# A change to a kernel

A Trainium2 kernel in Tile. Each change is traced through the code before it is run; then its result is given, and at the end why.

## The inputs

From the reference program:

~~~python
kernel_name = 'mk_adaln_d2_jaxref_r8_197e6f'
~~~

The reference program's inputs, by name, type and shape:

~~~text
L0_attn_x: float32 [16, 256, 128]
L0_attn_Wqkv: float32 [128, 384]
L0_attn_bqkv: float32 [384]
L0_attn_Wout: float32 [128, 128]
L0_attn_bout: float32 [128]
L0_attn_rel_emb: float32 [511, 8]
L0_ffn_router_w: float32 [128, 16]
L0_ffn_router_b: float32 [16]
L0_ffn_gate_up_proj: float32 [16, 128, 256]
L0_ffn_gate_up_bias: float32 [16, 256]
L0_ffn_down_proj: float32 [16, 128, 128]
L0_ffn_down_bias: float32 [16, 128]
L0_c: float32 [16, 128]
L0_wmod: float32 [128, 768]
L1_attn_Wk: float32 [128, 1024]
L1_attn_Wv: float32 [128, 1024]
L1_attn_Wo: float32 [1024, 128]
L1_attn_gate: float32 [16, 2]
L1_attn_freqs: float32 [16, 64]
L1_ffn_W_r: float32 [128, 128]
L1_ffn_W_k: float32 [128, 128]
L1_ffn_W_v: float32 [128, 128]
L1_ffn_mu_r: float32 [128]
L1_ffn_mu_k: float32 [128]
L1_c: float32 [16, 128]
L1_wmod: float32 [128, 768]
~~~

## The kernel

This version passes the check below. Parts that the changes do not touch are left out, as marked.

~~~python
import math
from contextlib import ExitStack
import concourse.bass as bass
import concourse.tile as tile
from concourse import mybir
from concourse.bass import ts
from concourse.masks import make_identity
from concourse._compat import with_exitstack
F32 = mybir.dt.float32
# ... lines 10 to 22 stand in the diff
GONE = -3.0e38
HD = 1024
NJ = HD // P
PHASE = 10.0
ROUND = 12582912.0
TWO_PI = 2.0 * math.pi
TWO_PI_IN = 6.283185
PI_IN = 3.1415925
TWO_PI_HI = 6.28125
TWO_PI_LO = TWO_PI - TWO_PI_HI
@with_exitstack
def tile_adaln_two_layers(ctx: ExitStack, tc: tile.TileContext, a: dict, out: bass.AP):
# ... lines 35 to 74 stand in the diff
        t = sp.tile(shape, F32, tag=name, name=name)
        nc.sync.dma_start(t, src)
        return t
    cT = [load_setup("cT0", [P, B], a["c0T"])]
    wmod = [load_setup("wmod0", [P, 6 * D], a["wmod0"])]
    cT.append(load_setup("cT1", [P, B], a["c1T"]))
    wmod.append(load_setup("wmod1", [P, 6 * D], a["wmod1"]))
    x = []
    for b in range(B):
        t = const.tile([P, NIT, D], F32, tag=f"x{b}", name=f"x{b}")
        x.append(t)
    def load_x(b):
# ... lines 87 to 113 stand in the diff
        nc.sync.dma_start(gates[i * 64 : (i + 1) * 64], by_parity[i].partition_broadcast(64))
    wr_now = load("wr_now", [P, D], a["WrT"])
    wk_now = load("wk_now", [P, D], a["WkT"])
    w_v = load("w_v", [P, D], a["WvT"])
    mu_r = load("mu_r", [P, 1], a["mu_r"])
    mu_k = load("mu_k", [P, 1], a["mu_k"])
    def gated(dst, src, tag):
        shape = list(dst.shape)
        sign = sp.tile(shape, F32, tag=f"{tag}_sign", name=f"{tag}_sign")
        nc.vector.tensor_scalar(sign, src, 0.0, 2.0, ALU.is_ge, ALU.mult)
        size = sp.tile(shape, F32, tag=f"{tag}_size", name=f"{tag}_size")
        nc.vector.scalar_tensor_tensor(size, sign, 1.0, src, ALU.subtract, ALU.mult)
        nc.vector.tensor_scalar(size, size, 0.25, None, ALU.max)
        nc.vector.scalar_tensor_tensor(dst, sign, 1.0, size, ALU.subtract, ALU.mult)
    mod, rows = [], []
    for n in range(2):
        sig = sp.tile([P, B], F32, tag=f"silu_sig{n}", name=f"silu_sig{n}")
        nc.scalar.activation(sig, cT[n], AF.Sigmoid)
        sc = sp.tile([P, B], F32, tag=f"silu{n}", name=f"silu{n}")
        nc.vector.tensor_mul(sc, cT[n], sig)
        pm = ps_m.tile([P, 6, B], F32, tag="m", name=f"pmod{n}")
        for k in range(6):
            nc.tensor.matmul(pm[:, k, :], wmod[n][:, ts(k, D)], sc, start=True, stop=True)
        m = const.tile([P, 6, B], F32, tag=f"mod{n}", name=f"mod{n}")
        nc.vector.tensor_copy(m, pm)
        for k in (1, 4):
            nc.vector.tensor_scalar(m[:, k, :], m[:, k, :], 1.0, None, ALU.add)
        mod.append(m)
        pg = ps_m.tile([B, 2, D], F32, tag="m", name=f"pgate{n}")
        for i, k in enumerate((2, 5)):
            nc.tensor.matmul(pg[:, i, :], sc, wmod[n][:, ts(k, D)], start=True, stop=True)
        g = const.tile([B, 2, D], F32, tag=f"gate_rows{n}", name=f"gate_rows{n}")
        gated(g, pg, f"gr{n}")
        rows.append(g)
    gaT1 = const.tile([P, B], F32, tag="gaT1", name="gaT1")
# ... lines 149 to 155 stand in the diff
            for q in range(4):
                pb = ps_s.tile([P, 4, D], F32, tag="s", name=f"p_{tag}_{q}")
                for k in range(4):
                    nc.tensor.matmul(pb[:, k, :], pick[:, 4 * q + k, :], rows[n][:, i, :], start=True, stop=True)
# ... lines 160 to 165 stand in the diff
        for i in range(NIT):
            nc.vector.bn_stats(stats[:, i, :], x[b][:, i, :])
            nc.vector.bn_aggr(mv[:, i, :], stats[:, i, :])
        rstd = small.tile([P, NIT], F32, tag="rstd", name=f"rstd_{tag}_{b}")
        nc.gpsimd.tensor_scalar(rstd, mv[:, :, 1], EPS, None, ALU.add)
        nc.gpsimd.tensor_tensor(rstd, rstd, neg_half, ALU.pow)
        hn = small.tile([P, NIT, D], F32, tag="hn", name=f"hn_{tag}_{b}")
        for i in range(NIT):
            nc.vector.tensor_scalar(
                hn[:, i, :], x[b][:, i, :], mv[:, i, 0:1], rstd[:, i : i + 1], ALU.subtract, ALU.mult
            )
        pt = ps_m.tile([P, NIT, P], F32, tag="m", name=f"pln_{tag}_{b}")
        for i in range(NIT):
            nc.tensor.transpose(pt[:, i, :], hn[:, i, :], ident)
        nc.scalar.activation(
            dst,
            pt.rearrange("p i t -> p (i t)"),
            AF.Identity,
            bias=mod[n][:, shift, b : b + 1],
            scale=mod[n][:, scale, b : b + 1],
# ... lines 186 to 191 stand in the diff
            lg = logit[c]
            shape = [P, 4, NE]
            def tl(nm):
                return small.tile(shape, F32, tag=f"rt_{nm}", name=f"rt_{nm}_{c}")
            def wide(t):
# ... lines 197 to 202 stand in the diff
                at = tl("at")
                nc.vector.tensor_tensor(at, left, wide(most), ALU.is_equal)
                nc.vector.tensor_tensor(at, at, ramp.unsqueeze(1).to_broadcast(shape), ALU.mult)
                first = small.tile([P, 4], F32, tag="rt_first", name=f"rt_first_{c}_{k}")
                nc.vector.tensor_reduce(first, at, AX.X, ALU.max)
                nc.vector.tensor_tensor(at, at, wide(first), ALU.is_equal)
# ... lines 209 to 214 stand in the diff
            nc.vector.tensor_tensor(e, lg, wide(top), ALU.subtract)
            nc.scalar.activation(e, e, AF.Exp)
            nc.vector.tensor_tensor(e, e, chosen, ALU.mult)
            total = small.tile([P, 4], F32, tag="rt_total", name=f"rt_total_{c}")
# ... lines 219 to 345 stand in the diff
                psc = ps_m.tile([NE, 4, P], F32, tag="m", name=f"psc_{c}")
                for i in range(4):
                    nc.tensor.transpose(psc[:, i, :], score[c][:, i, :], ident)
                scT = mp.tile([NE, 4, P], F32, tag="scT", name=f"scT_{c}")
                nc.vector.tensor_copy(scT, psc)
                pb = ps_m.tile([P, 4, D], F32, tag="m", name=f"pbias_{c}")
                for i in range(4):
                    nc.tensor.matmul(pb[:, i, :], scT[:, i, :], b_dn, start=True, stop=True)
                acc = mp.tile([P, 4, D], F32, tag="acc", name=f"acc_{c}")
                nc.vector.tensor_copy(acc, pb)
                h2 = hT2[c].rearrange("p k t -> p (k t)")
                prev = None
                def down(e, act):
                    pd = ps_t.tile([P, 4, D], F32, tag="t", name=f"pd_{c}_{e}")
                    for i in range(4):
                        nc.tensor.matmul(pd[:, i, :], act[:, ts(i, P)], w_dn[:, e, :], start=True, stop=True)
                    for i in range(4):
                        nc.vector.scalar_tensor_tensor(
                            acc[:, i, :], pd[:, i, :], score[c][:, i, e : e + 1], acc[:, i, :], ALU.mult, ALU.add
                        )
                for e in range(NE):
                    pg = ps_s.tile([P, 512], F32, tag="s", name=f"pg_{c}_{e}")
                    nc.tensor.matmul(pg, w_gu[:, e, 0 : 2 * D : 2], h2, start=True, stop=True)
                    pu = ps_s.tile([P, 512], F32, tag="s", name=f"pup_{c}_{e}")
                    nc.tensor.matmul(pu, w_gu[:, e, 1 : 2 * D : 2], h2, start=True, stop=True)
                    g = mp3.tile([P, 512], F32, tag="g", name=f"g_{c}_{e}")
                    nc.vector.tensor_scalar(g, pg, b_gu[:, 0, e : e + 1], LIMIT, ALU.add, ALU.min)
                    u = mp3.tile([P, 512], F32, tag="u", name=f"u_{c}_{e}")
                    nc.scalar.activation(u, pu, AF.Identity, bias=b_gu[:, 1, e : e + 1])
                    sg = mp3.tile([P, 512], F32, tag="sg", name=f"sg_{c}_{e}")
                    nc.scalar.activation(sg, g, AF.Sigmoid, scale=ALPHA)
                    nc.gpsimd.tensor_scalar(u, u, LIMIT, -LIMIT, ALU.min, ALU.max)
                    nc.gpsimd.tensor_tensor(sg, g, sg, ALU.mult)
                    act = mp3.tile([P, 512], F32, tag="act", name=f"act_{c}_{e}")
                    nc.vector.scalar_tensor_tensor(act, u, 1.0, sg, ALU.add, ALU.mult)
                    if prev is not None:
                        down(*prev)
                    prev = (e, act)
                down(*prev)
                for k in range(2):
                    b = 2 * c + k
                    part = acc[:, 2 * k : 2 * k + 2, :]
                    nc.gpsimd.tensor_tensor(
                        part, part, gb0[:, b, :].unsqueeze(1).to_broadcast([P, NIT, D]), ALU.mult
# ... lines 390 to 396 stand in the diff
    before = []
    for nm, w, mu in (("r", wr_now, mu_r), ("k", wk_now, mu_k)):
        rest = const.tile([P, 1], F32, tag=f"rest_{nm}", name=f"rest_{nm}")
        nc.vector.tensor_scalar(rest, mu, -1.0, 1.0, ALU.mult, ALU.add)
        t = const.tile([P, D], F32, tag=f"w{nm}_before", name=f"w{nm}_before")
        nc.vector.tensor_scalar(t, w, rest, None, ALU.mult)
# ... lines 403 to 409 stand in the diff
        for h in range(2):
            theta = sp.tile([P, 4, T], F32, tag="theta", name=f"theta{h}")
            for k in range(4):
                nc.vector.tensor_scalar(theta[:, k, :], times, freqs[:, 4 * h + k : 4 * h + k + 1], None, ALU.mult)
            turns = sp.tile([P, 4, T], F32, tag="turns", name=f"turns{h}")
            nc.vector.tensor_scalar(turns, theta, 1.0 / TWO_PI, ROUND, ALU.mult, ALU.add)
            nc.vector.tensor_scalar(turns, turns, ROUND, None, ALU.subtract)
            for part in (TWO_PI_HI, TWO_PI_LO):
                nc.vector.scalar_tensor_tensor(theta, turns, -part, theta, ALU.mult, ALU.add)
            nc.vector.tensor_scalar(theta, theta, PI_IN, -PI_IN, ALU.min, ALU.max)
            nc.scalar.activation(rotor[:, 4 * h : 4 * h + 4, 1, :], theta, AF.Sin)
            nc.scalar.activation(turns, theta, AF.Abs)
            nc.scalar.activation(rotor[:, 4 * h : 4 * h + 4, 0, :], turns, AF.Sin, bias=half_pi, scale=-1.0)
    with tc.tile_pool(name="holo", bufs=2) as hp, tc.tile_pool(name="holo1", bufs=1) as hp1:
        phasor = []
        for i in range(2):
            t = hp1.tile([P, 2, 2, T + 1], F32, tag=f"phasor{i}", name=f"phasor{i}")
            nc.gpsimd.memset(t[:, :, :, 0:1], 0.0)
            phasor.append(t)
        def tokens(c):
            hT = hp.tile([P, 2, T], F32, tag="hT3", name=f"hT3_{c}")
            for k in range(2):
                modulated(2 * c + k, 1, 0, 1, hT[:, k, :], "a1")
            return hT
# ... lines 434 to 436 left out
        def out_project(j, m_pos, m_assoc, po):
            for i, (w, m) in enumerate(((w_pos, m_pos), (w_assoc, m_assoc))):
                for k in range(2):
                    nc.tensor.matmul(
                        po,
# ... lines 442 to 444 left out
                        stop=(j == NJ - 1 and i == 1 and k == 1),
                    )
        def holo_end(c, po):
            o = hp.tile([P, 2, T], F32, tag="oT3", name=f"oT3_{c}")
            for k in range(2):
                b = 2 * c + k
                nc.scalar.activation(o[:, k, :], po[:, ts(k, T)], AF.Identity, scale=gaT1[:, b : b + 1])
            pt = ps_m.tile([P, 2, NIT, D], F32, tag="m", name=f"pho_{c}")
            for k in range(2):
                for i in range(NIT):
                    nc.tensor.transpose(pt[:, k, i, :], o[:, k, ts(i, P)], ident)
            for k in range(2):
                b = 2 * c + k
                for i in range(NIT):
                    nc.vector.scalar_tensor_tensor(
                        x[b][:, i, :], pt[:, k, i, :], inv_sqrt_t[:, i : i + 1], x[b][:, i, :], ALU.mult, ALU.add
                    )
        for c in range(NCH):
            hT = nxt.rearrange("p k t -> p (k t)")
            po = ps_t.tile([P, 2 * T], F32, tag="t", name=f"pout_{c}")
            for j in range(NJ):
                pk = ps_s.tile([P, 2 * T], F32, tag="s", name=f"pk1_{c}_{j}")
                nc.tensor.matmul(pk, w_k1[:, ts(j, P)], hT, start=True, stop=True)
                pv = ps_s.tile([P, 2 * T], F32, tag="s", name=f"pv1_{c}_{j}")
                nc.tensor.matmul(pv, w_v1[:, ts(j, P)], hT, start=True, stop=True)
                turn = hp.tile([P, 2, T], F32, tag="turn", name=f"turn_{c}_{j}")
# ... lines 471 to 487 left out
                ):
                    bound = hp.tile(both, F32, tag=f"bound_{nm}", name=f"bound_{nm}_{c}_{j}")
                    nc.gpsimd.tensor_tensor(bound, v2, bind, ALU.mult)
                    mem = hp.tile(both, F32, tag=f"mem_{nm}", name=f"mem_{nm}_{c}_{j}")
                    nc.vector.tensor_tensor_scan(
                        mem.rearrange("p s k t -> p (s k t)"),
                        keep.rearrange("p s t -> p (s t)"),
                        bound.rearrange("p s k t -> p (s k t)"),
                        0.0,
                        ALU.mult,
                        ALU.add,
                    )
                    nc.vector.tensor_tensor(mem, mem, probe, ALU.mult)
                    res.append(mem)
                if pend is not None:
                    out_project(*pend)
                    if pend[0] == NJ - 1:
                        holo_end(c - 1, pend[3])
                pend = (j, res[0], res[1], po)
# ... lines 507 to 510 left out
    with tc.tile_pool(name="mix", bufs=2) as xp, tc.tile_pool(name="mix1", bufs=1) as xp1:
        shifted = []
        for i in range(2):
            t = xp1.tile([P, 2, T + 1], F32, tag=f"shifted{i}", name=f"shifted{i}")
            nc.gpsimd.memset(t[:, :, 0:1], 0.0)
            shifted.append(t)
        for c in range(NCH):
            hz = shifted[c % 2]
            for k in range(2):
                modulated(2 * c + k, 1, 3, 4, hz[:, k, 1:], "f1")
            pk = ps_s.tile([P, 2, T], F32, tag="s", name=f"pk2_{c}")
            nc.tensor.matmul(pk, wk_now, hz[:, :, 1:], start=True, stop=False)
            nc.tensor.matmul(pk, wk_before, hz[:, :, 0:T], start=False, stop=True)
            pr = ps_t.tile([P, 2, NIT, D], F32, tag="t", name=f"pr2_{c}")
# ... lines 525 to 531 left out
            nc.scalar.activation(ka, pk, AF.Relu)
            nc.gpsimd.tensor_tensor(ka, ka, ka, ALU.mult)
            r = xp.tile([P, 2, NIT, D], F32, tag="r", name=f"r_{c}")
            nc.scalar.activation(r, pr, AF.Sigmoid)
            pv = ps_m.tile([P, 2, NIT, D], F32, tag="m", name=f"pv2_{c}")
            for k in range(2):
                for i in range(NIT):
                    nc.tensor.matmul(pv[:, k, i, :], ka[:, k, ts(i, P)], w_v, start=True, stop=True)
            y = xp.tile([P, 2, NIT, D], F32, tag="y2", name=f"y2_{c}")
            nc.vector.tensor_tensor(y, pv, r, ALU.mult)
            for k in range(2):
                b = 2 * c + k
                nc.gpsimd.tensor_tensor(
                    y[:, k], y[:, k], gb1[:, b, :].unsqueeze(1).to_broadcast([P, NIT, D]), ALU.mult
                )
                nc.vector.tensor_tensor(y[:, k], y[:, k], x[b], ALU.add)
                nc.sync.dma_start(out[b].rearrange("(i p) d -> p i d", p=P), y[:, k])
def _layout(inputs):
# ... lines 550 to 580 stand in the diff
        "wmod1": g["L1_wmod"],
        "freqs": g["L1_attn_freqs"].reshape(NJ, P).T,
        "gate_up": g["L0_ffn_gate_up_proj"],
        "gate_up_b": g["L0_ffn_gate_up_bias"].reshape(NE, D, 2).transpose(1, 2, 0),
        "down": g["L0_ffn_down_proj"],
        "down_b": g["L0_ffn_down_bias"],
        "Wk": g["L1_attn_Wk"],
        "Wv": g["L1_attn_Wv"],
        "Wo": g["L1_attn_Wo"],
        "gate": g["L1_attn_gate"],
        "WrT": g["L1_ffn_W_r"].T,
        "WkT": g["L1_ffn_W_k"].T,
        "WvT": g["L1_ffn_W_v"].T,
        "mu_r": g["L1_ffn_mu_r"][:, None],
        "mu_k": g["L1_ffn_mu_k"][:, None],
    }
    return {k: np.ascontiguousarray(v) for k, v in a.items()}
def kernel(**inputs):
    import concourse.bacc as _bacc
    import concourse.tile as _tile
    from concourse import mybir as _mybir
    from concourse.bass_utils import run_bass_kernel_spmd as _run
    nc = _bacc.Bacc("TRN2", target_bir_lowering=False, num_devices=1)
    arrays, args = {}, {}
    for name, v in _layout(inputs).items():
        arrays[f"in_{name}_dram"] = v
        args[name] = nc.dram_tensor(
            f"in_{name}_dram", v.shape, _mybir.dt.from_np(v.dtype), kind="ExternalInput"
        ).ap()
    out = nc.dram_tensor("out_0_dram", (B, T, D), F32, kind="ExternalOutput").ap()
# ... lines 611 to 614 left out
~~~

## The check

Each version is built for the chip and then run in the instruction-level simulator with its race detector on. The run must end, and the outputs must be finite and agree with the reference within bounds. A version can fail by a data race, a semaphore race, a deadlock, NaN or inf, wrong values, a read of memory that it has not written, or a refusal by the build. The simulator fills memory that was never written with NaN and refuses most reads of bytes that still belong to an earlier tile. Tile gives a tile its slot at its first write; tiles of one tag take their slots in the order in which the code first writes them, while other ready work may be reordered; a deadlock over slots is found when the kernel is built. The race detector takes semaphore waits and drains, with what follows from them, as order. Queue order serves between TensorE's matmuls and transposes, except in the row-tile case below; on another engine it does not order a compute instruction's write after an earlier compute instruction's read, whatever the distance. It also counts as data races, when nothing orders them, two engines on one PSUM bank and 32-partition quadrant, reads included; two matmuls from different row tiles of one tiling mode into one bank and quadrant; and two Pool instructions in which different Q7 cores both read or both write the same 16 partitions, the cores being counted from each operand's start partition. A wait on an engine's compute instruction covers its earlier compute instructions. Most reads of SBUF or PSUM bytes last written under another tensor's name are refused, padding included.

## Change 1, to the kernel above

~~~diff
--- before.py
+++ after.py
@@ -10,13 +10,17 @@
 AF = mybir.ActivationFunctionType
 ALU = mybir.AluOpType
 AX = mybir.AxisListType
+ENG = mybir.EngineType
+IN_ORDER = {ENG.PE, ENG.DVE, ENG.Activation, ENG.Pool}
 P = 128
 B, T, D = 16, 256, 128
 NIT = T // P
 NCH = B // 2
 EPS = 1e-5
 NH, DH = 16, 8
-NR = 4
+NU, NS = 2, 2
+NR = NU * NS
+ONES = 16
 QSCALE = 1.0 / math.sqrt(DH)
 NE, TOPK = 16, 4
 ALPHA, LIMIT = 1.702, 7.0
@@ -35,40 +39,29 @@
     nc = tc.nc
     const = ctx.enter_context(tc.tile_pool(name="const", bufs=1))
     small = ctx.enter_context(tc.tile_pool(name="small", bufs=4))
-    ps_s = ctx.enter_context(tc.tile_pool(name="ps_s", bufs=3, space=bass.MemoryType.PSUM))
-    ps_t = ctx.enter_context(tc.tile_pool(name="ps_t", bufs=2, space=bass.MemoryType.PSUM))
-    ps_m = ctx.enter_context(tc.tile_pool(name="ps_m", bufs=3, space=bass.MemoryType.PSUM))
+    def banks(stack):
+        return [
+            stack.enter_context(tc.tile_pool(name=nm, bufs=n, space=bass.MemoryType.PSUM))
+            for nm, n in (("ps_s", 3), ("ps_t", 2), ("ps_m", 3))
+        ]
+    first = ExitStack()
+    ps_s, ps_t, ps_m = banks(first)
     def load(name, shape, src):
         t = const.tile(shape, F32, tag=name, name=name)
         nc.sync.dma_start(t, src)
         return t
     ident = const.tile([P, P], F32, tag="ident", name="ident")
     make_identity(nc, ident)
-    neg_half = const.tile([P, NIT], F32, tag="neg_half", name="neg_half")
-    nc.gpsimd.memset(neg_half, -0.5)
+    neg_half4 = const.tile([P, 4], F32, tag="neg_half4", name="neg_half4")
+    nc.gpsimd.memset(neg_half4, -0.5)
+    neg_half = neg_half4[:, 0:NIT]
     half_pi = const.tile([P, 1], F32, tag="half_pi", name="half_pi")
     nc.gpsimd.memset(half_pi, math.pi / 2)
-    ones_row = const.tile([1, P], F32, tag="ones_row", name="ones_row")
-    nc.gpsimd.memset(ones_row, 1.0)
     ramp = const.tile([P, NE], F32, tag="ramp", name="ramp")
     nc.gpsimd.iota(ramp, [[-1, NE]], base=NE, channel_multiplier=0, allow_small_or_imprecise_dtypes=True)
     inv_sqrt_t = const.tile([P, NIT], F32, tag="inv_sqrt_t", name="inv_sqrt_t")
     nc.gpsimd.iota(inv_sqrt_t, [[P, NIT]], base=1, channel_multiplier=1, allow_small_or_imprecise_dtypes=True)
     nc.gpsimd.tensor_tensor(inv_sqrt_t, inv_sqrt_t, neg_half, ALU.pow)
-    keep = const.tile([P, 4, T], F32, tag="keep", name="keep")
-    nc.gpsimd.memset(keep, 1.0)
-    nc.gpsimd.memset(keep[:, :, 0:1], 0.0)
-    v_aug = []
-    for i in range(2):
-        t = const.tile([P, NIT, NH, 32], F32, tag=f"v_aug{i}", name=f"v_aug{i}")
-        nc.gpsimd.memset(t, 0.0)
-        nc.gpsimd.memset(t[:, :, :, DH : DH + 1], 1.0)
-        v_aug.append(t)
-    maxima = []
-    for i in range(3):
-        t = const.tile([P, NIT, P], F32, tag=f"maxima{i}", name=f"maxima{i}")
-        nc.gpsimd.memset(t, 0.0)
-        maxima.append(t)
     setup = tc.tile_pool(name="setup", bufs=1)
     sp = setup.__enter__()
     def load_setup(name, shape, src):
@@ -87,27 +80,21 @@
         nc.sync.dma_start(x[b], a["x"][b].rearrange("(i p) d -> p i d", p=P))
     load_x(0)
     load_x(1)
-    wq = load("wq", [P, NR, P], a["wq"])
-    wk = load("wk", [P, NR, P], a["wk"])
+    wq = load("wq", [P, NU, P], a["wq"])
+    wk = load("wk", [P, NU, P], a["wk"])
     wv = load("wv", [P, P], a["wv"])
     bq = load("bq", [P, NR], a["bq"])
-    bk = load("bk", [P, NR], a["bk"])
+    of_head = load("of_head", [P, NS], a["of_head"])
+    bk = load("bk", [P, NU], a["bk"])
     rel = load("rel", [P, T], a["rel"])
-    bv_bc = load("bv_bc", [P, D], a["bv"].partition_broadcast(P))
+    bv_col = load("bv_col", [P, 1], a["bv"])
     wout = load("wout", [P, D], a["wout"])
-    bout = load("bout", [1, D], a["bout"])
+    bout_bc = load("bout_bc", [P, D], a["bout"].partition_broadcast(P))
     wr = load("wr", [P, NE], a["router_w"])
     br_bc = load("br_bc", [P, NE], a["router_b"].partition_broadcast(P))
     for b in range(2, B):
         load_x(b)
     freqs = load("freqs", [P, NJ], a["freqs"])
-    w_gu = load("w_gu", [P, NE, 2 * D], a["gate_up"].rearrange("e h f -> h e f"))
-    b_gu = load("b_gu", [P, 2, NE], a["gate_up_b"])
-    w_dn = load("w_dn", [P, NE, D], a["down"].rearrange("e i h -> i e h"))
-    b_dn = load("b_dn", [NE, D], a["down_b"])
-    w_k1 = load("w_k1", [P, HD], a["Wk"])
-    w_v1 = load("w_v1", [P, HD], a["Wv"])
-    w_assoc = load("w_assoc", [P, NJ, D], a["Wo"].rearrange("(j p) f -> p j f", p=P))
     gates = const.tile([P, NJ, 2], F32, tag="gates", name="gates")
     by_parity = a["gate"].rearrange("(j two) c -> two j c", two=2)
     for i in range(2):
@@ -149,7 +136,7 @@
     gated(gaT1, mod[1][:, 2, :], "ga1")
     setup.__exit__(None, None, None)
     def spread(n, i, tag):
-        dst = const.tile([P, B, D], F32, tag=tag, name=tag)
+        dst = (const if i == 0 else late).tile([P, B, D], F32, tag=tag, name=tag)
         with tc.tile_pool(name=f"spread_{tag}", bufs=1) as pool:
             pick = pool.tile([B, B, P], F32, tag="pick", name=f"pick_{tag}")
             nc.vector.tensor_copy(pick, ident[0:B, 0:B].unsqueeze(2).to_broadcast([B, B, P]))
@@ -160,6 +147,7 @@
                 nc.any.tensor_copy(dst[:, 4 * q : 4 * q + 4, :], pb)
         return dst
     ga0 = spread(0, 0, "ga0")
+    first.close()
     def modulated(b, n, shift, scale, dst, tag):
         stats = small.tile([P, NIT, nc.vector.BN_STATS_DIM], F32, tag="stats", name=f"stats_{tag}_{b}")
         mv = small.tile([P, NIT, nc.vector.BN_AGGR_DIM], F32, tag="mv", name=f"mv_{tag}_{b}")
@@ -186,6 +174,14 @@
         )
     with tc.tile_pool(name="moe_in", bufs=1) as moe_in:
         hT2 = [moe_in.tile([P, 2, T], F32, tag=f"hT2_{c}", name=f"hT2_{c}") for c in range(NCH)]
+        def load_moe(name, shape, src):
+            t = moe_in.tile(shape, F32, tag=name, name=name)
+            nc.sync.dma_start(t, src)
+            return t
+        w_gu = load_moe("w_gu", [P, NE, 2 * D], a["gate_up"].rearrange("e h f -> h e f"))
+        b_gu = load_moe("b_gu", [P, 2, NE], a["gate_up_b"])
+        w_dn = load_moe("w_dn", [P, NE, D], a["down"].rearrange("e i h -> i e h"))
+        b_dn = load_moe("b_dn", [NE, D], a["down_b"])
         score = [moe_in.tile([P, 4, NE], F32, tag=f"score{c}", name=f"score{c}") for c in range(NCH)]
         logit = [moe_in.tile([P, 4, NE], F32, tag=f"logit{c}", name=f"logit{c}") for c in range(NCH)]
         def route(c):
@@ -197,6 +193,8 @@
                 return t.unsqueeze(2).to_broadcast(shape)
             left, top = lg, None
             for k in range(TOPK):
+                if k:
+                    yield "dve"
                 most = small.tile([P, 4], F32, tag=f"rt_most{min(k, 1)}", name=f"rt_most_{c}_{k}")
                 nc.vector.tensor_reduce(most, left, AX.X, ALU.max)
                 top = top if k else most
@@ -209,6 +207,7 @@
                 rest = tl("left")
                 nc.vector.scalar_tensor_tensor(rest, at, GONE, left, ALU.mult, ALU.add)
                 left = rest
+            yield "dve"
             chosen = tl("chosen")
             nc.vector.tensor_tensor(chosen, left, lg, ALU.not_equal)
             e = tl("exp")
@@ -219,127 +218,270 @@
             nc.vector.tensor_reduce(total, e, AX.X, ALU.add)
             nc.vector.reciprocal(total, total)
             nc.vector.tensor_tensor(score[c], e, wide(total), ALU.mult)
-        with tc.tile_pool(name="attn", bufs=2) as ap:
+        with ExitStack() as scope:
+            ap = scope.enter_context(tc.tile_pool(name="attn", bufs=2))
+            ap1 = scope.enter_context(tc.tile_pool(name="attn1", bufs=1))
+            p_s, p_st, p_m = (
+                scope.enter_context(tc.tile_pool(name=nm, bufs=n, space=bass.MemoryType.PSUM))
+                for nm, n in (("pa_s", 1), ("pa_st", 1), ("pa_m", 2))
+            )
+            scope.enter_context(tc.manual_schedule(engines=IN_ORDER))
+            v_aug = []
+            for i in range(2):
+                t = ap1.tile([P, 4, NH, 32], F32, tag=f"v_aug{i}", name=f"v_aug{i}")
+                nc.gpsimd.memset(t, 0.0)
+                nc.gpsimd.memset(t[:, :, :, DH : DH + 1], 1.0)
+                v_aug.append(t)
+            maxima = []
+            for i in range(3):
+                t = ap1.tile([P, NIT, P], F32, tag=f"maxima{i}", name=f"maxima{i}")
+                nc.gpsimd.memset(t, 0.0)
+                maxima.append(t)
+            def bank(shape, nm):
+                return p_m.tile(shape, F32, tag="m", name=nm)
+            pb = bank([P, D], "pbias")
+            nc.tensor.matmul(pb, bv_col.to_broadcast([P, P]), wout, start=True, stop=True)
+            bias = ap1.tile([P, D], F32, tag="bias", name="bias")
+            nc.vector.tensor_tensor(bias, pb, bout_bc, ALU.add)
+            ga_bias = ap1.tile([P, B, D], F32, tag="ga_bias", name="ga_bias")
+            nc.gpsimd.tensor_tensor(ga_bias, ga0, bias.unsqueeze(1).to_broadcast([P, B, D]), ALU.mult)
             qs, ks, outs = {}, {}, {}
-            def project(b):
-                hT = ap.tile([P, T], F32, tag="hT", name=f"hT_{b}")
-                modulated(b, 0, 0, 1, hT, "a0")
-                qx = ap.tile([P, NR, T], F32, tag="qx", name=f"qx_{b}")
-                kx = ap.tile([P, NR, T], F32, tag="kx", name=f"kx_{b}")
-                for r2 in range(NR // 2):
-                    pq = ps_m.tile([P, 2, T], F32, tag="m", name=f"pq_{b}_{r2}")
-                    pk = ps_m.tile([P, 2, T], F32, tag="m", name=f"pk_{b}_{r2}")
-                    for i in range(2):
-                        r = 2 * r2 + i
-                        nc.tensor.matmul(pq[:, i, :], wq[:, r, :], hT, start=True, stop=True)
-                        nc.scalar.activation(qx[:, r, :], pq[:, i, :], AF.Identity, bias=bq[:, r : r + 1])
-                    for i in range(2):
-                        r = 2 * r2 + i
-                        nc.tensor.matmul(pk[:, i, :], wk[:, r, :], hT, start=True, stop=True)
-                        nc.vector.scalar_tensor_tensor(
-                            kx[:, r, :], pk[:, i, :], bk[:, r : r + 1], rel, ALU.add, ALU.add
+            rounds = [(b, r) for b in range(B) for r in range(NR)]
+            def scores(n):
+                b, r = rounds[n]
+                c, k = divmod(b, 2)
+                s = p_s.tile([P, 4, NIT, T], F32, tag="s", name=f"s_{n}")
+                for i in range(NIT):
+                    for g in range(4):
+                        rows_ = slice(32 * g, 32 * g + 32)
+                        nc.tensor.matmul(
+                            s[:, g, i, :],
+                            qs[c][rows_, r, k, ts(i, P)],
+                            ks[c][rows_, r // NS, k, :],
+                            start=True,
+                            stop=True,
                         )
-                pv = ps_m.tile([P, NIT, D], F32, tag="m", name=f"pv_{b}")
-                for i in range(NIT):
-                    nc.tensor.matmul(pv[:, i, :], hT[:, ts(i, P)], wv, start=True, stop=True)
-                    nc.vector.tensor_tensor(
-                        v_aug[b % 2][:, i, :, 0:DH],
-                        pv[:, i, :].rearrange("p (h d) -> p h d", d=DH),
-                        bv_bc.rearrange("p (h d) -> p h d", d=DH),
-                        ALU.add,
-                    )
-                qs[b], ks[b] = qx, kx
-                outs[b] = ap.tile([P, NIT, NH, DH], F32, tag="heads", name=f"heads_{b}")
-            def row_maxima(b, r):
-                mx = maxima[(b * NR + r) % 3]
-                for g in range(4):
-                    rows_ = slice(32 * g, 32 * g + 32)
-                    s = ps_s.tile([P, NIT, T], F32, tag="s", name=f"s_{b}_{r}_{g}")
-                    for i in range(NIT):
+                return s
+            def row_maxima(n, s):
+                mx = maxima[n % 3]
+                nc.vector.tensor_reduce(
+                    mx.rearrange("p i (g x) -> p g i x", x=32)[:, :, :, ONES], s, AX.X, ALU.max, negate=True
+                )
+                return mx
+            def turned(n, mx):
+                b, r = rounds[n]
+                c, k = divmod(b, 2)
+                pm = bank([P, NIT, P], f"pmx_{n}")
+                for i in range(NIT):
+                    nc.tensor.transpose(pm[:, i, :], mx[:, i, :], ident)
+                q2 = ap.tile([P, T], F32, tag="q2", name=f"q2_{n}")
+                nc.vector.tensor_tensor(q2, qs[c][:, r, k, :], pm.rearrange("p i t -> p (i t)"), ALU.add)
+                return q2
+            def weights(n, q2, e, half):
+                b, r = rounds[n]
+                c, k = divmod(b, 2)
+                st = p_st.tile([P, 2, NIT, T], F32, tag="st", name=f"st_{n}_{half}")
+                for i in range(NIT):
+                    for g in range(2):
+                        h = 2 * half + g
+                        rows_ = slice(32 * h, 32 * h + 32)
                         nc.tensor.matmul(
-                            s[:, i, :], qs[b][rows_, r, ts(i, P)], ks[b][rows_, r, :], start=True, stop=True
+                            st[:, g, i, :],
+                            ks[c][rows_, r // NS, k, ts(i, P)],
+                            q2[rows_, :],
+                            start=True,
+                            stop=True,
                         )
-                    nc.vector.tensor_reduce(mx[:, :, 32 * g], s, AX.X, ALU.max, negate=True)
-                return mx
-            def weights(b, r, mx):
-                pm = ps_m.tile([P, NIT, P], F32, tag="m", name=f"pmx_{b}_{r}")
-                for i in range(NIT):
-                    nc.tensor.transpose(pm[:, i, :], mx[:, i, :], ident)
-                q2 = ap.tile([P, T], F32, tag="q2", name=f"q2_{b}_{r}")
-                nc.vector.tensor_tensor(q2, qs[b][:, r, :], pm.rearrange("p i t -> p (i t)"), ALU.add)
-                e = ap.tile([P, 4, NIT, T], F32, tag="exp", name=f"exp_{b}_{r}")
-                for g in range(4):
-                    rows_ = slice(32 * g, 32 * g + 32)
-                    st = ps_t.tile([P, NIT, T], F32, tag="t", name=f"st_{b}_{r}_{g}")
-                    for i in range(NIT):
-                        nc.tensor.matmul(
-                            st[:, i, :], ks[b][rows_, r, ts(i, P)], q2[rows_, :], start=True, stop=True
-                        )
-                    nc.scalar.activation(e[:, g, :, :], st, AF.Exp, scale=QSCALE)
-                return e
-            def values(b, r, e):
-                po = ps_m.tile([P, T], F32, tag="m", name=f"po_{b}_{r}")
+                nc.scalar.activation(e[:, 2 * half : 2 * half + 2, :, :], st, AF.Exp, scale=QSCALE)
+            def values(n, e):
+                b, r = rounds[n]
+                c, k = divmod(b, 2)
+                po = bank([P, T], f"po_{n}")
                 for i in range(NIT):
                     for g in range(4):
                         nc.tensor.matmul(
                             po[32 * g : 32 * g + 32, :],
-                            v_aug[b % 2][:, i, 4 * r + g, :],
+                            v_aug[c % 2][:, 2 * k + i, 4 * r + g, :],
                             e[:, g, i, :],
                             start=(i == 0),
                             stop=(i == NIT - 1),
                         )
-                o = ap.tile([P, T], F32, tag="o", name=f"o_{b}_{r}")
-                nc.scalar.copy(o, po)
-                pt = ps_m.tile([P, NIT, 4, 32], F32, tag="m", name=f"pot_{b}_{r}")
-                for i in range(NIT):
-                    nc.tensor.transpose(pt[:, i, :, :], o[:, ts(i, P)], ident)
-                inv = small.tile([P, NIT, 4], F32, tag="inv", name=f"inv_{b}_{r}")
-                nc.vector.reciprocal(inv, pt[:, :, :, DH])
-                nc.vector.tensor_tensor(
-                    outs[b][:, :, 4 * r : 4 * r + 4, :],
-                    pt[:, :, :, 0:DH],
-                    inv.unsqueeze(3).to_broadcast([P, NIT, 4, DH]),
-                    ALU.mult,
-                )
+                if r == 0:
+                    outs[b] = ap.tile([P, NR, T], F32, tag="o", name=f"o_{b}")
+                nc.scalar.copy(outs[b][:, r, :], po)
+            def normalized(c, tag):
+                stats = small.tile([P, 4, nc.vector.BN_STATS_DIM], F32, tag="stats", name=f"stats_{tag}_{c}")
+                mv = small.tile([P, 4, nc.vector.BN_AGGR_DIM], F32, tag="mv", name=f"mv_{tag}_{c}")
+                rstd = small.tile([P, 4], F32, tag="rstd", name=f"rstd_{tag}_{c}")
+                hn = ap.tile([P, 4, D], F32, tag="hn4", name=f"hn_{tag}_{c}")
+                for k in range(2):
+                    for i in range(2 * k, 2 * k + 2):
+                        nc.vector.bn_stats(stats[:, i, :], x[2 * c + k][:, i % 2, :])
+                        nc.vector.bn_aggr(mv[:, i, :], stats[:, i, :])
+                    half = rstd[:, 2 * k : 2 * k + 2]
+                    nc.gpsimd.tensor_scalar(half, mv[:, 2 * k : 2 * k + 2, 1], EPS, None, ALU.add)
+                    nc.gpsimd.tensor_tensor(half, half, neg_half, ALU.pow)
+                    for i in range(2 * k, 2 * k + 2):
+                        nc.gpsimd.tensor_scalar(
+                            hn[:, i, :],
+                            x[2 * c + k][:, i % 2, :],
+                            mv[:, i, 0:1],
+                            rstd[:, i : i + 1],
+                            ALU.subtract,
+                            ALU.mult,
+                        )
+                    yield "dve"
+                return hn
+            def scaled(c, hn, shift, scale, dst, tag):
+                pt = bank([P, 4, P], f"pln_{tag}_{c}")
+                for i in range(4):
+                    nc.tensor.transpose(pt[:, i, :], hn[:, i, :], ident)
+                for k in range(2):
+                    b = 2 * c + k
+                    nc.scalar.activation(
+                        dst[:, k, :],
+                        pt[:, 2 * k : 2 * k + 2, :].rearrange("p i t -> p (i t)"),
+                        AF.Identity,
+                        bias=mod[0][:, shift, b : b + 1],
+                        scale=mod[0][:, scale, b : b + 1],
+                    )
+            def project(c):
+                hn = yield from normalized(c, "a0")
+                yield "mid"
+                hT = ap.tile([P, 2, T], F32, tag="hT", name=f"hT_{c}")
+                h2 = hT.rearrange("p k t -> p (k t)")
+                scaled(c, hn, 0, 1, hT, "a0")
+                qx = ap.tile([P, NR, 2, T], F32, tag="qx", name=f"qx_{c}")
+                kx = ap.tile([P, NU, 2, T], F32, tag="kx", name=f"kx_{c}")
+                for u in range(NU):
+                    yield "mid"
+                    pq = bank([P, 2, T], f"pq_{c}_{u}")
+                    nc.tensor.matmul(pq, wq[:, u, :], h2, start=True, stop=True)
+                    for s in range(NS):
+                        r = NS * u + s
+                        nc.scalar.activation(
+                            qx[:, r, :, :], pq, AF.Identity, bias=bq[:, r : r + 1], scale=of_head[:, s : s + 1]
+                        )
+                    yield "end"
+                    pk = bank([P, 2, T], f"pk_{c}_{u}")
+                    nc.tensor.matmul(pk, wk[:, u, :], h2, start=True, stop=True)
+                    yield "take"
+                    nc.vector.scalar_tensor_tensor(
+                        kx[:, u, :, :],
+                        pk,
+                        bk[:, u : u + 1],
+                        rel.unsqueeze(1).to_broadcast([P, 2, T]),
+                        ALU.add,
+                        ALU.add,
+                    )
+                yield "mid"
+                pv = bank([P, 4, D], f"pv_{c}")
+                for i in range(4):
+                    nc.tensor.matmul(pv[:, i, :], h2[:, ts(i, P)], wv, start=True, stop=True)
+                nc.scalar.copy(v_aug[c % 2][:, :, :, 0:DH], pv.rearrange("p i (h d) -> p i h d", d=DH))
+                qs[c], ks[c] = qx, kx
             def attn_end(b):
-                pu = ps_m.tile([P, NIT, P], F32, tag="m", name=f"pu_{b}")
-                for i in range(NIT):
-                    nc.tensor.transpose(pu[:, i, :], outs[b][:, i, :, :].rearrange("p h d -> p (h d)"), ident)
+                o = outs.pop(b)
+                on = ap.tile([P, NIT, NH, DH], F32, tag="heads", name=f"heads_{b}")
+                for i in range(NIT):
+                    yield "end"
+                    pt = bank([P, NR, P], f"pot_{b}_{i}")
+                    for r in range(NR):
+                        nc.tensor.transpose(pt[:, r, :], o[:, r, ts(i, P)], ident)
+                    yield "take"
+                    heads_ = pt.rearrange("p r (g x) -> p (r g) x", x=32)
+                    inv = small.tile([P, NH], F32, tag="inv", name=f"inv_{b}_{i}")
+                    nc.vector.reciprocal(inv, heads_[:, :, DH])
+                    nc.vector.tensor_tensor(
+                        on[:, i, :, :], heads_[:, :, 0:DH], inv.unsqueeze(2).to_broadcast([P, NH, DH]), ALU.mult
+                    )
+                yield "mid"
+                pu = bank([P, NIT, P], f"pu_{b}")
+                for i in range(NIT):
+                    nc.tensor.transpose(pu[:, i, :], on[:, i, :, :].rearrange("p h d -> p (h d)"), ident)
                 oT = ap.tile([P, NIT, P], F32, tag="oT", name=f"oT_{b}")
                 nc.scalar.copy(oT, pu)
-                py = ps_m.tile([P, NIT, D], F32, tag="m", name=f"py_{b}")
-                for i in range(NIT):
-                    nc.tensor.matmul(py[:, i, :], oT[:, i, :], wout, start=True, stop=False)
-                    nc.tensor.matmul(py[:, i, :], ones_row, bout, start=False, stop=True)
+                yield "end"
+                py = bank([P, NIT, D], f"py_{b}")
+                for i in range(NIT):
+                    nc.tensor.matmul(py[:, i, :], oT[:, i, :], wout, start=True, stop=True)
+                yield "take"
                 y = ap.tile([P, NIT, D], F32, tag="y", name=f"y_{b}")
-                nc.vector.tensor_tensor(y, py, ga0[:, b, :].unsqueeze(1).to_broadcast([P, NIT, D]), ALU.mult)
+                wide = [P, NIT, D]
+                nc.vector.tensor_tensor(y, py, ga0[:, b, :].unsqueeze(1).to_broadcast(wide), ALU.mult)
+                nc.gpsimd.tensor_tensor(x[b], x[b], ga_bias[:, b, :].unsqueeze(1).to_broadcast(wide), ALU.add)
                 nc.gpsimd.tensor_tensor(x[b], x[b], y, ALU.add)
-                c, k = divmod(b, 2)
-                modulated(b, 0, 3, 4, hT2[c][:, k, :], "f0")
-                pl = ps_m.tile([P, NIT, NE], F32, tag="m", name=f"pl_{b}")
-                for i in range(NIT):
-                    nc.tensor.matmul(pl[:, i, :], hT2[c][:, k, ts(i, P)], wr, start=True, stop=True)
-                nc.vector.tensor_tensor(
-                    logit[c][:, 2 * k : 2 * k + 2, :], pl, br_bc.unsqueeze(1).to_broadcast([P, NIT, NE]), ALU.add
-                )
-                if k:
-                    route(c)
-            rounds = [(b, r) for b in range(B) for r in range(NR)]
-            project(0)
+            def to_experts(c):
+                yield "dve"
+                hn = yield from normalized(c, "f0")
+                yield "mid"
+                scaled(c, hn, 3, 4, hT2[c], "f0")
+                yield "end"
+                pl = bank([P, 4, NE], f"pl_{c}")
+                h2 = hT2[c].rearrange("p k t -> p (k t)")
+                for i in range(4):
+                    nc.tensor.matmul(pl[:, i, :], h2[:, ts(i, P)], wr, start=True, stop=True)
+                yield "take"
+                nc.vector.tensor_tensor(logit[c], pl, br_bc.unsqueeze(1).to_broadcast([P, 4, NE]), ALU.add)
+                yield from route(c)
+            tasks = []
+            def start(steps, first=False):
+                t = [next(steps), steps]
+                tasks.insert(0, t) if first else tasks.append(t)
+            def take_step(place, all_of_them=False):
+                for t in list(tasks):
+                    if t[0] == place:
+                        t[0] = next(t[1], None)
+                        if t[0] is None:
+                            tasks.remove(t)
+                        if not all_of_them:
+                            return
+            start(project(0))
+            while tasks:
+                for place in ("dve", "mid", "end", "take"):
+                    take_step(place)
             mxs, es = {}, {}
             for n in range(len(rounds) + 2):
+                if n < len(rounds) and n % (2 * NR) == 0 and rounds[n][0] + 2 < B:
+                    start(project(rounds[n][0] // 2 + 1), first=True)
+                now = 1 <= n <= len(rounds)
+                if now:
+                    q2 = turned(n - 1, mxs.pop(n - 1))
                 if n < len(rounds):
-                    b, r = rounds[n]
-                    mxs[n] = row_maxima(b, r)
-                    if r == 2 and b + 1 < B:
-                        project(b + 1)
-                if 1 <= n <= len(rounds):
-                    es[n - 1] = weights(*rounds[n - 1], mxs.pop(n - 1))
+                    s = scores(n)
+                take_step("take", True)
+                take_step("dve")
+                if n < len(rounds):
+                    mxs[n] = row_maxima(n, s)
+                if now:
+                    es[n - 1] = ap.tile([P, 4, NIT, T], F32, tag="exp", name=f"exp_{n - 1}")
+                    weights(n - 1, q2, es[n - 1], 0)
                 if n >= 2:
-                    b, r = rounds[n - 2]
-                    values(b, r, es.pop(n - 2))
-                    if r == NR - 1:
-                        attn_end(b)
+                    values(n - 2, es.pop(n - 2))
+                take_step("mid")
+                if now:
+                    weights(n - 1, q2, es[n - 1], 1)
+                if n >= 2 and rounds[n - 2][1] == NR - 1:
+                    b = rounds[n - 2][0]
+                    start(attn_end(b))
+                    if b % 2:
+                        start(to_experts(b // 2))
+                take_step("end")
+            while tasks:
+                for place in ("take", "dve", "mid", "end"):
+                    take_step(place, place == "take")
+        ps_s, ps_t, ps_m = banks(ctx)
+        late = ctx.enter_context(tc.tile_pool(name="late", bufs=1, side="right"))
+        def load_late(name, shape, src):
+            t = late.tile(shape, F32, tag=name, name=name)
+            nc.sync.dma_start(t, src)
+            return t
+        w_k1 = load_late("w_k1", [P, HD], a["Wk"])
+        w_v1 = load_late("w_v1", [P, HD], a["Wv"])
+        w_assoc = load_late("w_assoc", [P, NJ, D], a["Wo"].rearrange("(j p) f -> p j f", p=P))
+        keep = late.tile([P, 4, T], F32, tag="keep", name="keep")
+        nc.gpsimd.memset(keep, 1.0)
+        nc.gpsimd.memset(keep[:, :, 0:1], 0.0)
         gb0 = spread(0, 1, "gb0")
         with tc.tile_pool(name="moe", bufs=2) as mp, tc.tile_pool(name="moe3", bufs=3) as mp3:
             for c in range(NCH):
@@ -390,7 +532,7 @@
                     )
                     nc.gpsimd.tensor_tensor(x[b], x[b], part, ALU.add)
     gb1 = spread(1, 1, "gb1")
-    w_pos = const.tile([P, NJ, D], F32, tag="w_pos", name="w_pos")
+    w_pos = late.tile([P, NJ, D], F32, tag="w_pos", name="w_pos")
     for j in range(NJ):
         nc.vector.tensor_scalar(w_pos[:, j, :], w_assoc[:, j, :], gates[:, j, 0:1], None, ALU.mult)
         nc.vector.tensor_scalar(w_assoc[:, j, :], w_assoc[:, j, :], gates[:, j, 1:2], None, ALU.mult)
@@ -403,7 +545,7 @@
         nc.vector.tensor_scalar(w, w, mu, None, ALU.mult)
         before.append(t)
     wr_before, wk_before = before
-    rotor = const.tile([P, NJ, 2, T], F32, tag="rotor", name="rotor")
+    rotor = late.tile([P, NJ, 2, T], F32, tag="rotor", name="rotor")
     with tc.tile_pool(name="phases", bufs=1) as sp:
         times = sp.tile([P, T], F32, tag="times", name="times")
         nc.gpsimd.iota(times, [[1, T]], base=0, channel_multiplier=0, allow_small_or_imprecise_dtypes=True)
@@ -550,31 +692,37 @@
     import numpy as np
     g = {k: np.asarray(v) for k, v in inputs.items()}
     f = np.float32
-    def padded_w(w):
-        o = np.zeros((D, NR, 4, 32), f)
-        o[:, :, :, 1 : 1 + DH] = w.reshape(D, NR, 4, DH)
-        return o.reshape(D, NR, P)
-    def padded_b(v, first):
-        o = np.zeros((NR, 4, 32), f)
-        o[:, :, 1 : 1 + DH] = v.reshape(NR, 4, DH)
-        o[:, :, 0] = first
-        return o.reshape(NR, P).T
+    def at_heads(v):
+        o = np.zeros(v.shape[:-1] + (NU, 4, 32), f)
+        v = v.reshape(v.shape[:-1] + (NU, NS, 4, DH))
+        for s in range(NS):
+            o[..., :, :, s * DH : (s + 1) * DH] = v[..., :, s, :, :]
+        return o
+    of_head = np.zeros((4, 32, NS), f)
+    for s in range(NS):
+        of_head[:, s * DH : (s + 1) * DH, s] = 1.0
     wqkv, bqkv = g["L0_attn_Wqkv"], g["L0_attn_bqkv"]
+    bq = at_heads(bqkv[:D])
+    bq = np.stack([np.where(of_head[None, :, :, s] > 0, bq, f(0)) for s in range(NS)], 1)
+    bk = at_heads(bqkv[D : 2 * D])
+    bk[..., ONES] = 1.0
     rel = np.zeros((4, 32, T), f)
-    rel[:, 1 : 1 + DH, 1:] = g["L0_attn_rel_emb"][: T - 1].T[None]
+    for s in range(NS):
+        rel[:, s * DH : (s + 1) * DH, 1:] = g["L0_attn_rel_emb"][: T - 1].T[None]
     a = {
         "c0T": g["L0_c"].T,
         "wmod0": g["L0_wmod"],
         "x": g["L0_attn_x"],
-        "wq": padded_w(wqkv[:, :D]),
-        "wk": padded_w(wqkv[:, D : 2 * D]),
+        "wq": at_heads(wqkv[:, :D]).reshape(D, NU, P),
+        "wk": at_heads(wqkv[:, D : 2 * D]).reshape(D, NU, P),
         "wv": wqkv[:, 2 * D :],
-        "bq": padded_b(bqkv[:D], 0.0),
-        "bk": padded_b(bqkv[D : 2 * D], 1.0),
+        "bq": bq.reshape(NR, P).T,
+        "bk": bk.reshape(NU, P).T,
+        "of_head": of_head.reshape(P, NS),
         "rel": rel.reshape(P, T),
-        "bv": bqkv[2 * D :],
+        "bv": bqkv[2 * D :][:, None],
         "wout": g["L0_attn_Wout"],
-        "bout": g["L0_attn_bout"][None],
+        "bout": g["L0_attn_bout"],
         "router_w": g["L0_ffn_router_w"],
         "router_b": g["L0_ffn_router_b"],
         "c1T": g["L1_c"].T,
~~~

### Trace

**Step 1. The diff in order.**
- Constants: `NU, NS = 2, 2`, `ONES = 16`, and `IN_ORDER` over four engines.
- PSUM: pools come from `banks(...)`, opened once for the setup, closed, and opened again after attention. `pa_s`, `pa_st` and `pa_m` stand between.
- `neg_half4` is added. `ones_row` goes, and `keep`, `v_aug` and `maxima` move.
- Loads: `wq`/`wk` shrink to `NU`. `of_head`, `bv_col` and `bout_bc` are new. The MoE weights move to `moe_in`, and the holo weights to `late`.
- `spread` picks `const` or `late`.
- `route` becomes a generator.
- Attention is rewritten as rounds plus tasks (`project`, `attn_end`, `to_experts`) stepped at the places "take", "dve", "mid" and "end".
- `w_pos` and `rotor` go to `late`.
- `_layout` repacks q, k, their biases and `rel`.

**Step 2. Do the PSUM pools fit, and are row tiles apart?** `s` is [P,4,2,256] F32, which is 8192 B or 4 banks. `st` is 4096 B or 2 banks. `pa_m` has 2 banks. That makes 8 of 8, after `first.close()` and before `ps_s, ps_t, ps_m = banks(ctx)`. In `scores` the matmul from rows `32*g` writes `s[:, g, i, :]`, and one `g` is exactly 2 KiB, so each row tile has its own bank. In `weights`, half 0 uses row tiles 0 and 1, and half 1 uses 2 and 3 in the same two banks. Between them stands the Exp that releases the only `st` slot, so PE waits on ScalarE, which waited on the earlier matmuls. The Trainium skill demands exactly that different row tiles not share a bank at once, and here they do not.

**Step 3. Can the two `m` slots lock up in order?** An "end" step writes one bank, which is read at the next "take". `take_step("end")` advances one task only, so one such bank is open. In the next trip `turned` takes the other slot and reads it at once into `q2`; then `take_step("take", True)` frees the first. `values` and "mid" steps read their banks in the same step. At most two are open: no cycle.

**Step 4. Is the repacking consistent?** Head = 8u + 4s + g = 4r + g with r = 2u + s, which matches `v_aug[..., 4 * r + g, :]`. Rows s·8 to s·8+7 of each 32 hold the head. `scale=of_head[:, s : s + 1]` and the masked `bq` zero the other head and row 16. `bk[..., ONES] = 1.0` makes row 16 of k equal 1, and `maxima` column 32g+16 carries the negated maximum, so `q2` subtracts it. The bias bv·Wout + bout enters through `ga_bias`, valid because softmax weights sum to 1. The arithmetic agrees.

**Step 5. Is `project(c+1)` ready, and does it overwrite anything live?** It starts at n = 8c at the head of the list. Its dve steps fall at 8c and 8c+1, `scaled` at 8c+1, u=0 at 8c+2 (mid, end), u=1 at 8c+3, and `pv` at 8c+4. `scores(8c+8)` is later. The last reader of `v_aug` for chunk c−1 is `values(8c-1)` at n = 8c+1, before the copy at 8c+4. `qs[c-1]` is last read by `turned` at n = 8c, before the new `qx` at 8c+2. No conflict.

**Step 6. Does `to_experts(c)` read `x` after attention has been added to it?** The passing code ran `modulated(b, 0, 3, 4, ...)` after `nc.gpsimd.tensor_tensor(x[b], x[b], y, ALU.add)`. Now both are separate generators, begun together:
`start(attn_end(b))`
`if b % 2: start(to_experts(b // 2))`
Only the step order separates them, so chunk 0 is run by hand.
- n=5: `attn_end(0)` starts, and its pot i=0 runs at "end".
- n=6: take, then pot i=1 at "end".
- n=7: take, then mid (`pu`), then end (`py`).
- n=8: `project(2)` starts at the head. The take writes `x[0]`. "dve" goes to `project(2)`.
- n=9: "dve" goes to `project(2)`, its "mid" does `scaled`. `values(7)` runs, then `attn_end(1)` and `to_experts(0)` start; the latter stops at its first `yield "dve"`. "end" runs pot i=0 of batch 1.
- n=10: take normalises heads i=0, and `attn_end(1)` stands at "end". "dve" runs `normalized(0,"f0")` with k=0 and reads `x[0]`, already updated. "mid" and "end" go to `project(2)`.
- n=11: take serves `project(2)`. "dve" runs k=1: `nc.vector.bn_stats(stats[:, i, :], x[2 * c + k][:, i % 2, :])` with 2c+k = 1, and the Pool `hn` for batch 1. "end" goes again to `project(2)`.
- n=12: `project(2)` finishes at "mid", and "end" writes pot i=1 of batch 1.
- n=13: take, mid (`pu`), end (`py`).
- n=14: take issues `x[1] += ga_bias` and `x[1] += y`.

The read of `x[1]` at n=11 is issued three trips before the write at n=14.

**Step 7. Could anything restore the order?** Tile derives dependencies from the order in which the code issues instructions, so the reads at n=11 become earlier reads and the adds at n=14 wait on them. This is a clean write-after-read, hence no race, but the values are pre-attention. Without contention from `project`, `attn_end` needs take/end at n+1, take/mid/end at n+2 and the adds at n+3, while k=1 is read at n+2; it is still early. For the last chunk, both start at n=65 and the drain loop goes take, dve, mid, end: k=0 in pass 1, k=1 in pass 2, `x[15]` written in pass 3. The same miss occurs there. An older route holding "dve" may delay some middle chunks, but chunk 0 has no older `to_experts`.

**Step 8. How large is the effect?** For batch 1, the LayerNorm, the router logits, the top-4 choice and the expert inputs use x without its attention term. The gates are pushed to magnitude at least 0.25 by `gated` (`nc.vector.tensor_scalar(size, size, 0.25, None, ALU.max)`), so the missing term is not negligible, and the MoE result is added through an equally floored gate. All numbers stay finite.

**Step 9. Remaining places.** `bv_col.to_broadcast([P, P])` is a step-0 stationary operand; whether the builder takes it, and `manual_schedule` itself, the printed lines do not decide. Space: attn is about 64 KiB, attn1 28, moe_in 44, const about 35, well under 208. `late` is opened before `spread(0, 1, ...)` uses it. The partially written `rstd`, `mv` and `stats` are filled part by part before each part is read. `ExitStack first` and the local names `first` do not collide.

**Step 10. Weighing.** No race, slot cycle or unwritten read was found. The certain fault, on every schedule, is the read of `x[1]` in `to_experts(0)` before `attn_end(1)` updates it. The run should finish with finite but wrong outputs.

Verdict before the run: it gives wrong values (chance of passing: 6 in 100).

### Result

The version deadlocked.

~~~text
DeadlockException: Deadlock detected!
Tile o_9_2514 (needed by I-2515, InstTensorCopy from kernel.py::311) is waiting for a slot of tag 'o' of pool 'attn' (bufs=2); all of that tag's slots are held by o_7_2051, o_8_2279.
If the tiles on a line above must be live at the same time, raise bufs= for their tag or give some of them another tag.
  line 759, in kernel: with _tile.TileContext(nc) as tc:
~~~

## Trying a fix

`o_9`, written at n=38, finds both slots held by `o_7` and `o_8`. `o_7` is free only after `attn_end(7)` transposes i=1 at an "end". Per chunk `project` asks two "end" steps, two `attn_end` six, `to_experts` one: nine in eight trips, one served each. "dve" is also nine; "mid" queues behind `project`. By n=38 `attn_end(7)` has only i=0. There `pu_6` waits for its ScalarE copy behind the blocked `o_9` copy, `py_6` waits for that, and the transposes of `o_7` come later on PE. The new one-step `take_step` calls set this off. A repair can fit the steps into eight trips: read `pk` at once, and serve every "dve" and "mid", which leave no bank open. More `o` slots only postpone it. Step 6's early `x` read needs `to_experts` begun by `attn_end`.

~~~diff
--- before.py
+++ after.py
@@ -363,8 +363,6 @@
                             qx[:, r, :, :], pq, AF.Identity, bias=bq[:, r : r + 1], scale=of_head[:, s : s + 1]
                         )
-                    yield "end"
                     pk = bank([P, 2, T], f"pk_{c}_{u}")
                     nc.tensor.matmul(pk, wk[:, u, :], h2, start=True, stop=True)
-                    yield "take"
                     nc.vector.scalar_tensor_tensor(
                         kx[:, u, :, :],
@@ -412,4 +410,6 @@
                 nc.gpsimd.tensor_tensor(x[b], x[b], ga_bias[:, b, :].unsqueeze(1).to_broadcast(wide), ALU.add)
                 nc.gpsimd.tensor_tensor(x[b], x[b], y, ALU.add)
+                if b % 2:
+                    start(to_experts(b // 2))
             def to_experts(c):
                 yield "dve"
@@ -451,5 +451,5 @@
                     s = scores(n)
                 take_step("take", True)
-                take_step("dve")
+                take_step("dve", True)
                 if n < len(rounds):
                     mxs[n] = row_maxima(n, s)
@@ -459,5 +459,5 @@
                 if n >= 2:
                     values(n - 2, es.pop(n - 2))
-                take_step("mid")
+                take_step("mid", True)
                 if now:
                     weights(n - 1, q2, es[n - 1], 1)
@@ -465,6 +465,4 @@
                     b = rounds[n - 2][0]
                     start(attn_end(b))
-                    if b % 2:
-                        start(to_experts(b // 2))
                 take_step("end")
             while tasks:
~~~

Seven "end" steps now fall in eight trips. `attn_end(b)` issues its second transposes at 4b+6 or 4b+7, before `o_{b+2}` at 4b+10, and no backlog carries over. `to_experts(c)` starts after both updates of `x`, since an older `attn_end` stays ahead. Several "mid" steps in one trip each read their `m` banks before the next step, so two slots suffice. The remaining risk is a fault elsewhere in the rewritten attention that the deadlock hid. Chance of passing: 83 in 100.

The patched version passed the check.

The run confirms that the patched program builds without the slot cycle and gives right values; it was not run on a chip. It cures the fault, but no hunk was tested alone, and the early read of `x` never showed as a failure. Given up are the places "end" and "take" between `pk` and its read, and the limit of one "dve" and one "mid" step per trip. "More `o` slots only postpone it" is too strong: with 16 batches, enough slots could outlast the backlog.

## Why change 1 failed

A slot comes back only with its tile's last access, which for `o` is a read, and by its name `IN_ORDER` keeps the four engines that it lists in code order. A late reader alone is no deadlock: at n=30 `o_7` is first written before pot i=1 of batch 5, but nothing ahead of that pot on TensorE waits for the copy. Before the change, `values` copied and transposed its own `o` in one call.

The trace in hindsight. No step visited tag `o`. Step 3 tested only the two `m` banks and ended "no cycle"; step 5 followed `v_aug` and `qx`, not `outs[b]`. Step 3 also took a read issued in the same step as a bank freed; at n=38 the reads of `po_36` and `pu_6` are stuck on ScalarE and both `m` slots stay held. Step 10 then reported no slot cycle and expected the run to finish. It was assumed that `attn_end` keeps pace. Step 6 already showed `project(2)` taking the "end" of n=10 and n=11 from `attn_end(1)`; running that on to n=38 shows the stop.

Step 6's chunk-0 order recounts correctly: `x[1]` is read at n=11 and updated at n=14. That second fault follows from the code, but no run showed it, because the deadlock stopped the build first. The patched version lacks it, since an odd batch's `attn_end` starts `to_experts` after its own update of `x`. Step 7's pass numbers for the last chunk ignored the backlog and are wrong: carried on in code order, k=1 reads `x[15]` in pass 7 of the drain loop and the update comes in pass 8. Its conclusion that the read is early there too still holds.

To carry over. When generator tasks get one step per place and trip, count the steps demanded per period against those granted, and run the backlog forward; where a tile's last reader is issued after the write that needs its slot, check whether that reader, or anything ahead of it on its engine, waits for the write, directly or through another engine.
